# A change to a kernel

A Trainium2 kernel in raw Bass. Each change is traced through the code before it is run; then its result is given, and at the end why.

## The inputs

The reference program's inputs, by name, type and shape:

~~~text
x: float32 [100000, 64]
src: int32 [25000]
dst: int32 [25000]
edge_attr_64: float32 [25000, 64]
L0_gnn_W1: float32 [64, 64]
L0_gnn_b1: float32 [64]
L0_gnn_W2: float32 [64, 64]
L0_gnn_b2: float32 [64]
L1_gnn_W1: float32 [64, 64]
L1_gnn_b1: float32 [64]
L1_gnn_gamma1: float32 [64]
L1_gnn_beta1: float32 [64]
L1_gnn_W2: float32 [64, 64]
L1_gnn_b2: float32 [64]
L1_gnn_gamma2: float32 [64]
L1_gnn_beta2: float32 [64]
L1_gnn_W3: float32 [64, 64]
L1_gnn_b3: float32 [64]
L1_gnn_gamma3: float32 [64]
L1_gnn_beta3: float32 [64]
~~~

## The kernel

This version passes the check below. Parts that the changes do not touch are left out, as marked.

~~~python
import concourse.bass as bass
from concourse import mybir
from contextlib import ExitStack
F32 = mybir.dt.float32
F16 = mybir.dt.float16
I32 = mybir.dt.int32
ACT = mybir.ActivationFunctionType
ALU = mybir.AluOpType
AX = mybir.AxisListType
P = 128
N, E, F = 100000, 25000, 64
HYPER = 3125
EPS = 1e-5
G = 16
# ... lines 15 to 21 stand in the diff
TILES = -(-E // P)
LANES = 7
STEPS = TILES // LANES
EP = TILES * P
PAD_NODE = NP - 1
ROWS2 = TILES - P
HDUMMY = HYPER
HROWS = 26 * P
HW = F + 1
def node_chunks(table, rows=NP):
    return table[0:rows, :].rearrange("(c p g) f -> c p (g f)", p=P, g=G)
def chunk_of(view, c):
    return view[bass.ds(c, 1), :, :].rearrange("a p n -> (a p) n")
class Net:
    def __init__(self, nc, ctx, args):
        self.nc, self.args = nc, args
        def sb(name, shape, dt=F32):
            return ctx.enter_context(nc.sbuf_tensor(name, shape, dt))
        def dram(name, shape, dt=F32):
            return nc.dram_tensor(name, shape, dt, kind="Internal").ap()
        self.passed = ctx.enter_context(nc.semaphore("passed"))
        self.x1 = dram("x1_rows", (NP + P, F))
# ... lines 44 to 46 left out
        self.z = dram("z_units", (NC, P, G // 2 * P))
# ... lines 48 to 61 left out
        self.dinv = sb("dinv", [P, COLS])
        self.far_share = sb("far_share", [P, COLS])
        self.ident = sb("ident", [P, P])
        self.before = sb("before", [P, P])
        self.pair_mean = sb("pair_mean", [P, P])
        self.part = sb("part", [P, 1])
        self.eps = sb("eps", [P, 1])
        self.conv_w = [sb(f"conv_w{i}", [F, F]) for i in range(2)]
        self.conv_b = [sb(f"conv_b{i}", [P, F]) for i in range(2)]
        self.gcn_w = [sb(f"gcn_w{i}", [P, P]) for i in range(3)]
        self.gcn_b = sb("gcn_b", [P, 3])
# ... lines 73 to 75 left out
        self.e2_last = sb("e2_last", [P, F])
# ... lines 77 to 79 left out
class Chain:
    def __init__(self, engine, sem, base=0):
        self.engine, self.sem, self.base, self.n = engine, sem, base, 0
    def __call__(self, instruction):
        self.n += 1
        instruction.then_inc(self.sem, 1)
        self.engine.wait_ge(self.sem, self.base + self.n)
def load_tables(net):
    nc, a = net.nc, net.args
    with ExitStack() as ctx:
        def sb(name, shape, dt=F32):
            return ctx.enter_context(nc.sbuf_tensor(f"load_{name}", shape, dt))
        def sem(name):
            return ctx.enter_context(nc.semaphore(f"load_{name}"))
        names = ["src", "dst", "next"]
        rows = {n: sb(f"{n}_rows", [P, 2, P], I32) for n in names}
# ... lines 96 to 104 left out
        padded, edges_in, rows_ready, cols_ready = sem("padded"), sem("edges_in"), sem("rows_ready"), sem("cols_ready")
        consts_ready, zero_ready = sem("consts_ready"), sem("zero_ready")
        weights_in, copied, zeroed, padded_out = sem("weights_in"), sem("copied"), sem("zeroed"), sem("padded_out")
        flags_ready, flags_out, dve_step, pool_step = sem("flags_ready"), sem("flags_out"), sem("dve_step"), sem("pool_step")
        with nc.Block() as block:
            @block.sync
            def _(sp):
# ... lines 112 to 114 left out
                count = 0
# ... lines 116 to 132 left out
            def _(act):
# ... lines 134 to 137 left out
                for i in range(3):
                    for h in range(2):
                        part = slice(h * F, (h + 1) * F)
# ... lines 141 to 216 left out
def count_nodes(net):
    nc = net.nc
    half = COLS // 2
    with ExitStack() as ctx:
        def sb(name, shape, dt=F32):
            return ctx.enter_context(nc.sbuf_tensor(f"count_{name}", shape, dt))
        def sem(name):
            return ctx.enter_context(nc.semaphore(f"count_{name}"))
# ... lines 225 to 243 left out
        counts = {n: [ctx.enter_context(nc.psum_tensor(f"{n}_count{h}", [P, 512], F32)) for h in range(2)] for n in names}
        iotas_ready, hots_ready, hots_used = sem("iotas_ready"), [sem("hots_ready0"), sem("hots_ready1")], [sem("hots_used0"), sem("hots_used1")]
        light_hot, light_used, counted = sem("light_hot"), sem("light_used"), sem("counted")
# ... lines 247 to 249 left out
        dve_step, earlier_step, degree_ready, root_ready = sem("dve_step"), sem("earlier_step"), sem("degree_ready"), sem("root_ready")
# ... lines 251 to 378 left out
def nodes_to_hyperedges(net, stage, sems):
# ... lines 380 to 382 left out
    with ExitStack() as ctx:
        def sb(name, shape, dt=F32):
            return ctx.enter_context(nc.sbuf_tensor(f"h{stage}_{name}", shape, dt))
        src_i, to_i = sb("src_i", [P, LANES], I32), sb("to_i", [P, LANES], I32)
        got, work, scal = sb("got", [P, LANES, F]), sb("work", [P, LANES, F]), sb("scal", [P, LANES, 2])
        mean, scale = sb("mean", [P, LANES]), sb("scale", [P, LANES])
        msg, summed = sb("msg", [P, LANES, HW]), sb("summed", [P, LANES, HW])
        same = sb("same", [P, LANES, P])
        sums = ctx.enter_context(nc.psum_tensor(f"h{stage}_sums", [P, 512], F32))
        idx_ready, gathered, same_in, act_in, act_out, msg_ready, sums_ready, summed_ready, added = (sems[n][0] for n in
            ("h_idx_ready", "h_gathered", "h_same_in", "h_act_in", "h_act_out", "h_msg_ready", "h_sums_ready", "h_summed_ready", "h_added"))
        dve_step, scal_in = sems["h_dve_step"][stage], sems["h_scal_in"][0]
# ... lines 395 to 400 left out
        def over_features(t, width=F):
            return t.rearrange("p (u o) -> p u o", o=1).broadcast_to([P, LANES, width])
        def over_tiles(t):
            return t.rearrange("p (o f) -> p o f", o=1).broadcast_to([P, LANES, F])
        with nc.Block() as block:
# ... lines 406 to 417 left out
            def _(pool):
                loop, first = light_rounds(pool)
                with loop as i:
                    r = i + first
                    wait_alone(pool, idx_ready, 2 * r + 2, net)
                    for u in range(LANES):
                        at = bass.IndirectOffsetOnAxis(ap=src_i[:, u:u + 1], axis=0)
# ... lines 425 to 476 left out
            def _(pe):
                loop, first = light_rounds(pe)
                with loop as i:
# ... lines 480 to 483 left out
                    for u in range(LANES):
                        last = nc.tensor.matmul(sums[:, u * HW:(u + 1) * HW], same[:, u, :], msg[:, u, :], start=True, stop=True)
                    last.then_inc(sums_ready, 1)
def hyperedges_to_nodes(net, stage, sems):
# ... lines 488 to 491 left out
    with ExitStack() as ctx:
        def sb(name, shape, dt=F32):
            return ctx.enter_context(nc.sbuf_tensor(f"n{stage}_{name}", shape, dt))
        from_i, src_i, to_i = (sb(n, [P, LANES], I32) for n in ("from_i", "src_i", "to_i"))
        src_row = sb("src_row", [P, LANES, P], I32)
        got, last_got, scal = sb("got", [P, LANES, HW]), sb("last_got", [P, HW]), sb("scal", [P, LANES, 2])
        inverse, mean, mean_t, summed = sb("inverse", [P, LANES]), sb("mean", [P, LANES, F]), sb("mean_t", [F, LANES * P]), sb("summed", [P, LANES * F])
        same, earlier = sb("same", [P, LANES, P]), sb("earlier", [P, LANES, P])
        n_earlier, row, dummy = sb("n_earlier", [P, LANES]), sb("row", [P, LANES]), sb("dummy", [P, 1])
        turned = ctx.enter_context(nc.psum_tensor(f"n{stage}_turned", [P, 1024], F32))
        product = ctx.enter_context(nc.psum_tensor(f"n{stage}_product", [P, 512], F32))
        last_in, idx_ready, to_ready, gathered, row_in, row_used = (sems[n][0] for n in
            ("n_last_in", "n_idx_ready", "n_to_ready", "n_gathered", "n_row_in", "n_row_used"))
        mean_ready, turned_ready, mean_t_ready, product_ready, summed_ready, added, scal_in = (sems[n][0] for n in
            ("n_mean_ready", "n_turned_ready", "n_mean_t_ready", "n_product_ready", "n_summed_ready", "n_added", "n_scal_in"))
        dve_step = sems["n_dve_step"][stage]
# ... lines 508 to 516 left out
        with nc.Block() as block:
# ... lines 518 to 546 left out
            def _(dve):
# ... lines 548 to 552 left out
                nc.vector.tensor_scalar(mean[:, 0, :], last_got[:, 0:F], inverse[:, 0:1], None, ALU.mult).then_inc(mean_ready, 1)
                loop, first = light_rounds(dve)
                dve.wait_ge(turned_ready, first + (stage + 1))
                nc.vector.tensor_copy(mean_t[:, 0:P], turned[0:F, 0:P]).then_inc(mean_t_ready, 1)
# ... lines 557 to 559 left out
                with loop as i:
# ... lines 561 to 569 left out
                    step(nc.vector.tensor_tensor(earlier[:, :, :], same[:, :, :],
                                                 net.before[:, :].rearrange("p (o k) -> p o k", o=1).broadcast_to([P, LANES, P]), ALU.mult))
                    step(nc.vector.tensor_reduce(n_earlier[:, :], earlier[:, :, :], AX.X, ALU.add))
                    step(nc.vector.tensor_scalar(n_earlier[:, :], n_earlier[:, :], 0.0, None, ALU.is_equal))
                    step(nc.vector.tensor_scalar(row[:, :], src, dummy[:, :], None, ALU.subtract))
                    step(nc.vector.tensor_tensor(row[:, :], row[:, :], n_earlier[:, :], ALU.mult))
                    nc.vector.tensor_scalar(to_i[:, :], row[:, :], dummy[:, :], None, ALU.add).then_inc(to_ready, 1)
                    dve.wait_ge(gathered, 16 * LANES * r + 16 * LANES)
                    step(nc.vector.tensor_scalar(inverse[:, :], got[:, :, F:HW].rearrange("p u o -> p (u o)"), 1.0, None, ALU.max))
                    step(nc.vector.reciprocal(inverse[:, :], inverse[:, :]))
                    if stage == 1:
                        dve.wait_ge(scal_in, 16 * LANES * i + 16 * LANES)
                        step(nc.vector.tensor_tensor(inverse[:, :], inverse[:, :], scal[:, :, 1:2].rearrange("p u o -> p (u o)"), ALU.mult))
                    step(nc.vector.tensor_tensor(inverse[:, :], inverse[:, :], tiles_of(net.light, i), ALU.mult))
                    nc.vector.tensor_tensor(mean[:, :, :], got[:, :, 0:F], over(inverse[:, :], F), ALU.mult).then_inc(mean_ready, 1)
                    assert step.n == n_steps
                    dve.wait_ge(turned_ready, r + (stage + 2))
                    nc.vector.tensor_copy(mean_t[:, :], turned[0:F, 0:LANES * P]).then_inc(mean_t_ready, 1)
                    dve.wait_ge(product_ready, r + (stage + 2))
                    nc.vector.tensor_copy(summed[:, :], product[:, 0:LANES * F]).then_inc(summed_ready, 1)
            @block.tensor
            def _(pe):
                def through_w(n, tiles, to_sum):
                    pe.wait_ge(mean_ready, n)
                    for u in range(tiles):
                        last = nc.tensor.matmul(turned[0:F, u * P:(u + 1) * P], mean[:, u, :], to_sum(u), start=True, stop=True)
                    last.then_inc(turned_ready, 1)
                    pe.wait_ge(mean_t_ready, n)
                    for u in range(tiles):
                        last = nc.tensor.matmul(product[:, u * F:(u + 1) * F], mean_t[:, u * P:(u + 1) * P],
                                                net.conv_w[stage][:, :], start=True, stop=True)
                    last.then_inc(product_ready, 1)
                loop, first = light_rounds(pe)
                through_w(first + (stage + 1), 1, lambda u: net.ident[:, :])
# ... lines 604 to 609 stand in the diff
        def sb(name, shape, dt=F32):
# ... lines 611 to 696 stand in the diff
        def sb(name, shape, dt=F32):
            return ctx.enter_context(nc.sbuf_tensor(f"e{layer}_{name}", shape, dt))
        B = 2
        src_i = [sb(f"src_i{b}", [P, LANES], I32) for b in range(B)]
        dst_i = [sb(f"dst_i{b}", [P, LANES], I32) for b in range(B)]
        same = [sb(f"same{b}", [P, LANES, P]) for b in range(B)]
        got = [sb(f"got{b}", [P, LANES, F]) for b in range(B)]
        summed = sb("summed", [P, STEPS, LANES * F])
        to_add = [sb(f"to_add{b}", [P, LANES, F]) for b in range(B)]
        sums = [ctx.enter_context(nc.psum_tensor(f"e{layer}_sums{b}", [P, 512], F32)) for b in range(B)]
        src_ready, same_in, gathered, sums_ready, summed_ready, add_ready = (sems[n] for n in
            ("src_ready", "same_in", "gathered", "sums_ready", "summed_ready", "add_ready"))
        added, v_copied = sems["added"], sems["v_copied"][0]
        done = layer * (STEPS // B)
        src_cols = net.src_idx[:, :].rearrange("p (u i) -> p i u", u=LANES)
        dst_cols = net.dst_idx[:, :].rearrange("p (u i) -> p i u", u=LANES)
        with nc.Block() as block:
            @block.sync
            def _(sp):
                sp.dma_start(net.v[0:NP, :].rearrange("(a b) f -> a (b f)", b=64),
                             net.y.rearrange("(a b) f -> a (b f)", b=64)).then_inc(v_copied, 16)
                with sp.Fori(0, STEPS // B) as i:
                    for b in range(B):
                        sp.wait_ge(sums_ready[b], done + i)
                        sp.dma_start(same[b][:, :, :].rearrange("p u k -> p (u k)"),
                                     chunk_of(net.same_dst, i * B + b)).then_inc(same_in[b], 16)
            @block.gpsimd
            def _(pool):
                unsorted = pool.value_load(net.bounds[0:1, 1:2], min_val=0, max_val=1)
                with pool.Fori(0, STEPS // B) as i:
                    for b in range(B):
                        pool.wait_ge(src_ready[b], done + i + 1)
                        wait_alone(pool, sums_ready[b], done + i, net)
# ... lines 730 to 733 left out
                pool.wait_ge(v_copied, 16 * layer + 16)
                with pool.Fori(0, STEPS // B) as i:
                    for b in range(B):
                        pool.wait_ge(add_ready[b], 2 * (done + i) + 2)
                        for u in range(LANES):
                            before = 16 * STEPS * layer + 32 * i + 16 * (b + (u > 0))
                            pool.wait_ge(added[u - 1], before * unsorted)
                            wait_alone(pool, added[u], 16 * STEPS * layer + 32 * i + 16 * b, net)
# ... lines 742 to 745 left out
                for u in range(LANES):
                    pool.wait_ge(added[u], 16 * STEPS * (layer + 1))
            @block.vector
            def _(dve):
                with dve.Fori(0, STEPS // B) as i:
                    for b in range(B):
                        wait_alone(dve, gathered[b], 16 * LANES * (done + i), net)
                        nc.vector.tensor_copy(src_i[b][:, :], src_cols[:, bass.ds(i * B + b, 1), :].rearrange("p a u -> p (a u)")
                                              ).then_inc(src_ready[b], 1)
                    for b in range(B):
                        dve.wait_ge(sums_ready[b], done + i + 1)
                        nc.vector.tensor_copy(summed[:, bass.ds(i * B + b, 1), :].rearrange("p a n -> p (a n)"),
                                              sums[b][:, 0:LANES * F]).then_inc(summed_ready[b], 1)
                for b in range(B):
                    dve.wait_ge(summed_ready[b], done + STEPS // B)
                def stage_adds(b, at):
                    nc.vector.tensor_copy(dst_i[b][:, :], dst_cols[:, bass.ds(at, 1), :].rearrange("p a u -> p (a u)")
                                          ).then_inc(add_ready[b], 1)
                    nc.vector.tensor_copy(to_add[b][:, :, :].rearrange("p u f -> p (u f)"),
                                          summed[:, bass.ds(at, 1), :].rearrange("p a n -> p (a n)")).then_inc(add_ready[b], 1)
                for b in range(B):
                    stage_adds(b, b)
                with dve.Fori(1, STEPS // B) as i:
                    for b in range(B):
                        for u in range(LANES - 1):
                            dve.wait_ge(added[u], 16 * STEPS * layer + 32 * i + 16 * (b - 1))
                        wait_alone(dve, added[LANES - 1], 16 * STEPS * layer + 32 * i + 16 * (b - 1), net)
                        stage_adds(b, i * B + b)
            @block.tensor
            def _(pe):
                with pe.Fori(0, STEPS // B) as i:
                    for b in range(B):
                        pe.wait_ge(same_in[b], 16 * (done + i) + 16)
                        pe.wait_ge(gathered[b], 16 * LANES * (done + i) + 16 * LANES)
                        pe.wait_ge(summed_ready[b], done + i)
                        for u in range(LANES):
# ... lines 782 to 888 stand in the diff
        def sb(name, shape, dt=F32):
            return ctx.enter_context(nc.sbuf_tensor(f"f{layer}_{name}", shape, dt))
        mv, moments, mean, var, square, root = sb("mv", [P, 2]), sb("moments", [P, 2]), sb("mean", [P, 1]), sb("var", [P, 1]), sb("square", [P, 1]), sb("root", [P, 1])
        mixed = ctx.enter_context(nc.psum_tensor(f"f{layer}_mixed", [P, 512], F32))
        moments_ready, mixed_ready, var_ready, root_ready, dve_step = (sems[n][0] for n in
            ("moments_ready", "mixed_ready", "var_ready", "root_ready", "factor_step"))
        with nc.Block() as block:
            @block.vector
            def _(dve):
                step = Chain(dve, dve_step, layer * 8)
                step(nc.vector.bn_aggr(mv[:, :], stats[:, :, :].rearrange("p c s -> p (c s)")))
                step(nc.vector.tensor_copy(moments[:, 0:1], mv[:, 0:1]))
                nc.vector.scalar_tensor_tensor(out=moments[:, 1:2], in0=mv[:, 0:1], scalar=mv[:, 0:1], in1=mv[:, 1:2],
                                               op0=ALU.mult, op1=ALU.add).then_inc(moments_ready, 1)
                dve.wait_ge(mixed_ready, layer + 1)
                step(nc.vector.tensor_copy(mean[:, :], mixed[:, 0:1]))
                step(nc.vector.tensor_tensor(square[:, :], mean[:, :], mean[:, :], ALU.mult))
                nc.vector.tensor_tensor(var[:, :], mixed[:, 1:2], square[:, :], ALU.subtract).then_inc(var_ready, 1)
                dve.wait_ge(root_ready, layer + 1)
                step(nc.vector.reciprocal(root[:, :], root[:, :]))
                step(nc.vector.tensor_tensor(factor[:, :], root[:, :], net.gamma[:, layer:layer + 1], ALU.mult))
                step(nc.vector.tensor_tensor(offset[:, :], mean[:, :], factor[:, :], ALU.mult))
                step(nc.vector.tensor_tensor(offset[:, :], net.beta[:, layer:layer + 1], offset[:, :], ALU.subtract))
                assert step.n == 8
            @block.tensor
            def _(pe):
                pe.wait_ge(moments_ready, layer + 1)
                nc.tensor.matmul(mixed[:, 0:2], net.pair_mean[:, :], moments[:, :], start=True, stop=True).then_inc(mixed_ready, 1)
            @block.scalar
            def _(act):
                act.wait_ge(var_ready, layer + 1)
# ... lines 920 to 1001 stand in the diff
                    elif not (isinstance(c, int) and c == NC - 1):
                        pool.dma_start(chunk_of(out_chunks, c), flat).then_inc(stored[k], 16)
                    else:
                        tail = out[(NC - 1) * CHUNK:N, :].rearrange("(p g) f -> p (g f)", g=G)
# ... lines 1006 to 1014 stand in the diff
        def sems(names, n):
            return {name: [ctx.enter_context(nc.semaphore(f"{name}{k}")) for k in range(n)] for name in names}
        load_tables(net)
        count_nodes(net)
        conv_sems = sems(("h_idx_ready", "h_gathered", "h_same_in", "h_act_in", "h_act_out", "h_msg_ready", "h_sums_ready",
                          "h_summed_ready", "h_added", "h_scal_in", "n_last_in", "n_idx_ready", "n_to_ready", "n_gathered",
                          "n_row_in", "n_row_used", "n_mean_ready", "n_turned_ready", "n_mean_t_ready", "n_product_ready",
                          "n_summed_ready", "n_added", "n_scal_in"), 1) | sems(("h_dve_step", "n_dve_step"), 2)
        for stage in range(2):
            nodes_to_hyperedges(net, stage, conv_sems)
            hyperedges_to_nodes(net, stage, conv_sems)
        norm_nodes(net)
        stats = ctx.enter_context(nc.sbuf_tensor("stats", [P, 2 * NC, 6], F32))
        factor = ctx.enter_context(nc.sbuf_tensor("factor", [P, 1], F32))
# ... lines 1029 to 1036 stand in the diff
            with nc.sbuf_tensor(f"z_kept{layer}", [P, KEPT * G * F], F32) as z_kept:
                transform(net, layer, node_sems, stats, z_kept)
                batch_norm_factors(net, layer, factor_sems, stats, factor, offset)
                normalise(net, layer, norm_sems, factor, offset, out, z_kept)
_INS = ["x", "src", "dst", "L0_gnn_W1", "L0_gnn_b1", "L0_gnn_W2", "L0_gnn_b2"] + [
    f"L1_gnn_{n}{i}" for i in (1, 2, 3) for n in ("W", "b", "gamma", "beta")]
def kernel(**inputs):
    import numpy as np
# ... lines 1045 to 1055 left out
~~~

## The check

Each version is built for the chip and then run in the instruction-level simulator with its race detector on. The run must end, and the outputs must be finite and agree with the reference within bounds. A version can fail by a data race, a semaphore race, a deadlock, NaN or inf, wrong values, a read of memory that it has not written, or a refusal by the build. The simulator fills memory that was never written with NaN and refuses most reads of bytes that still belong to an earlier tile.

## Change 1, to the kernel above

~~~diff
--- before.py
+++ after.py
@@ -15,7 +15,9 @@
 CHUNK = P * G
 NC = -(-N // CHUNK)
 NP = NC * CHUNK
+SLOTS = 4
 KEPT = 36
+SPILLED = (-(-(NC - KEPT) // 2), (NC - KEPT) // 2)
 TAIL_P = (N - (NC - 1) * CHUNK) // G
 COLS = NC * G
 DUMMY = NP
@@ -604,6 +606,27 @@
                 with loop as i:
                     r = i + first
                     through_w(r + (stage + 2), LANES, lambda u: same[:, u, :])
+def chunk_ticks(engine, *stages):
+    last_lag = max(lag for _, lag in stages)
+    turn = KEPT // SLOTS
+    def ticks(i, at, k_range=range(SLOTS)):
+        for k in k_range:
+            for step, lag in stages:
+                n = SLOTS * at + k - lag
+                if 0 <= n < NC:
+                    step(SLOTS * i + (k - lag), n % SLOTS, i + (n // SLOTS - at), n < KEPT)
+    ticks(0, 0)
+    with engine.Fori(1, turn) as i:
+        ticks(i, turn - 1)
+    ticks(turn, turn)
+    with engine.Fori(turn + 1, NC // SLOTS) as i:
+        ticks(i, turn + 1)
+    ticks(NC // SLOTS, NC // SLOTS, range(1 + last_lag))
+def wait_chunks(engine, sem, before, chunks):
+    if not isinstance(chunks, int) or chunks > 0:
+        engine.wait_ge(sem, chunks + before)
+def slot_rounds(k):
+    return NC // SLOTS + (k < NC % SLOTS)
 def norm_nodes(net):
     nc = net.nc
     with ExitStack() as ctx:
@@ -611,86 +634,88 @@
             return ctx.enter_context(nc.sbuf_tensor(f"ln_{name}", shape, dt))
         def sem(name):
             return ctx.enter_context(nc.semaphore(f"ln_{name}"))
-        S = 2
         bias = sb("bias", [P, G, F])
-        xt = [sb(f"xt{k}", [P, G, F]) for k in range(S)]
-        far = [sb(f"far{k}", [P, G, F]) for k in range(S)]
-        dev = [sb(f"dev{k}", [P, G, F]) for k in range(S)]
-        sq = [sb(f"sq{k}", [P, G, F]) for k in range(S)]
-        h = [sb(f"h{k}", [P, G, F]) for k in range(S)]
-        mean = [sb(f"mean{k}", [P, G]) for k in range(S)]
-        var = [sb(f"var{k}", [P, G]) for k in range(S)]
-        scale = [sb(f"scale{k}", [P, G]) for k in range(S)]
-        bias_ready = sem("bias_ready")
-        loaded, far_ready, far_step, x_ready, dev_ready, sq_ready = ([sem(f"{n}{k}") for k in range(S)] for n in
-            ("loaded", "far_ready", "far_step", "x_ready", "dev_ready", "sq_ready"))
-        var_ready, root_ready, scaled, h_ready, stored = ([sem(f"{n}{k}") for k in range(S)] for n in
-            ("var_ready", "root_ready", "scaled", "h_ready", "stored"))
-        dve_step = [sem(f"dve_step{k}") for k in range(S)]
+        xt, far, dev, h = ([sb(f"{n}{k}", [P, G, F]) for k in range(SLOTS)] for n in ("xt", "far", "dev", "h"))
+        sq = [sb(f"sq{k}", [P, G, F]) for k in range(2)]
+        mean, var, scale = ([sb(f"{n}{k}", [P, G]) for k in range(SLOTS)] for n in ("mean", "var", "scale"))
+        far_ready, far_added, x_ready, mean_ready, dev_ready, sq_ready, var_ready, root_ready, scale_ready, h_ready, dve_step = (
+            sem(n) for n in ("far_ready", "far_added", "x_ready", "mean_ready", "dev_ready", "sq_ready", "var_ready",
+                             "root_ready", "scale_ready", "h_ready", "dve_step"))
+        loaded, x_stored, y_stored = ([sem(f"{n}{k}") for k in range(SLOTS)] for n in ("loaded", "x_stored", "y_stored"))
         x1, y = node_chunks(net.x1), node_chunks(net.y)
         def over_features(t):
             return t.rearrange("p (g o) -> p g o", o=1).broadcast_to([P, G, F])
+        def over_nodes(t):
+            return t.rearrange("p (o f) -> p o f", o=1).broadcast_to([P, G, F])
         def flat(t):
             return t[:, :, :].rearrange("p g f -> p (g f)")
-        def rounds(engine, body):
-            with engine.Fori(0, NC // S) as i:
-                for k in range(S):
-                    body(i, k, i * S + k)
-            body(NC // S, 0, NC - 1)
         with nc.Block() as block:
             @block.sync
             def _(sp):
-                def body(i, k, c):
-                    sp.wait_ge(stored[k], 32 * i)
+                def load(c, k, i, kept):
+                    sp.wait_ge(x_stored[k], 16 * i)
+                    wait_chunks(sp, dev_ready, 0, c - (SLOTS - 1))
                     sp.dma_start(flat(xt[k]), chunk_of(x1, c)).then_inc(loaded[k], 16)
-                rounds(sp, body)
+                def store(c, k, i, kept):
+                    sp.wait_ge(x_ready, c + 1)
+                    sp.dma_start(chunk_of(x1, c), flat(xt[k])).then_inc(x_stored[k], 16)
+                chunk_ticks(sp, (load, 0), (store, 2))
+                for k in range(SLOTS):
+                    sp.wait_ge(x_stored[k], 16 * slot_rounds(k))
             @block.gpsimd
             def _(pool):
-                nc.gpsimd.tensor_copy(bias[:, :, :], net.conv_b[1][:, :].rearrange("p (o f) -> p o f", o=1).broadcast_to([P, G, F])).then_inc(bias_ready, 1)
-                pool.wait_ge(bias_ready, 1)
-                def body(i, k, c):
-                    pool.wait_ge(x_ready[k], i)
+                def far_row(c, k, i, kept):
+                    wait_chunks(pool, x_ready, 0, c - (SLOTS - 1))
                     nc.gpsimd.tensor_tensor(far[k][:, :, :], over_features(net.far_share[:, bass.ds(c * G, G)]),
-                                            net.e2_last[:, :].rearrange("p (o f) -> p o f", o=1).broadcast_to([P, G, F]),
-                                            ALU.mult).then_inc(far_step[k], 1)
-                    pool.wait_ge(far_step[k], i + 1)
-                    nc.gpsimd.tensor_tensor(far[k][:, :, :], far[k][:, :, :], bias[:, :, :], ALU.add).then_inc(far_ready[k], 1)
-                rounds(pool, body)
+                                            over_nodes(net.e2_last[:, :]), ALU.mult).then_inc(far_ready, 1)
+                def deviation(c, k, i, kept):
+                    pool.wait_ge(mean_ready, c + 1)
+                    wait_chunks(pool, h_ready, 0, c - (SLOTS - 1))
+                    nc.gpsimd.tensor_tensor(dev[k][:, :, :], xt[k][:, :, :], over_features(mean[k][:, :]), ALU.subtract).then_inc(dev_ready, 1)
+                chunk_ticks(pool, (far_row, 0), (deviation, 1))
             @block.vector
             def _(dve):
-                def body(i, k, c):
-                    step = Chain(dve, dve_step[k], i * 3)
+                nc.vector.tensor_copy(bias[:, :, :], over_nodes(net.conv_b[1][:, :])).then_inc(dve_step, 1)
+                dve.wait_ge(dve_step, 1)
+                def add(c, k, i, kept):
+                    step = Chain(dve, dve_step, c * 2 + 1)
+                    dve.wait_ge(far_ready, c + 1)
+                    nc.vector.tensor_tensor(far[k][:, :, :], far[k][:, :, :], bias[:, :, :], ALU.add).then_inc(far_added, 1)
+                    dve.wait_ge(far_added, c + 1)
                     dve.wait_ge(loaded[k], 16 * i + 16)
-                    dve.wait_ge(far_ready[k], i + 1)
-                    nc.vector.tensor_tensor(xt[k][:, :, :], xt[k][:, :, :], far[k][:, :, :], ALU.add).then_inc(x_ready[k], 1)
-                    dve.wait_ge(x_ready[k], i + 1)
+                    nc.vector.tensor_tensor(xt[k][:, :, :], xt[k][:, :, :], far[k][:, :, :], ALU.add).then_inc(x_ready, 1)
+                    dve.wait_ge(x_ready, c + 1)
                     step(nc.vector.tensor_reduce(mean[k][:, :], xt[k][:, :, :], AX.X, ALU.add))
-                    step(nc.vector.tensor_scalar(mean[k][:, :], mean[k][:, :], 1.0 / F, None, ALU.mult))
-                    nc.vector.tensor_tensor(dev[k][:, :, :], xt[k][:, :, :], over_features(mean[k][:, :]), ALU.subtract).then_inc(dev_ready[k], 1)
-                    dve.wait_ge(sq_ready[k], i + 1)
-                    nc.vector.tensor_reduce(var[k][:, :], sq[k][:, :, :], AX.X, ALU.add).then_inc(var_ready[k], 1)
-                    dve.wait_ge(root_ready[k], i + 1)
+                    nc.vector.tensor_scalar(mean[k][:, :], mean[k][:, :], 1.0 / F, None, ALU.mult).then_inc(mean_ready, 1)
+                def variance(c, k, i, kept):
+                    dve.wait_ge(sq_ready, c + 1)
+                    nc.vector.tensor_reduce(var[k][:, :], sq[k % 2][:, :, :], AX.X, ALU.add).then_inc(var_ready, 1)
+                def scales(c, k, i, kept):
+                    step = Chain(dve, dve_step, c * 2 + 2)
+                    dve.wait_ge(root_ready, c + 1)
                     step(nc.vector.reciprocal(scale[k][:, :], scale[k][:, :]))
-                    nc.vector.tensor_tensor(scale[k][:, :], scale[k][:, :], net.dinv[:, bass.ds(c * G, G)], ALU.mult).then_inc(scaled[k], 1)
-                    dve.wait_ge(scaled[k], 2 * i + 1)
-                    nc.vector.tensor_tensor(dev[k][:, :, :], dev[k][:, :, :], over_features(scale[k][:, :]), ALU.mult).then_inc(scaled[k], 1)
-                rounds(dve, body)
+                    nc.vector.tensor_tensor(scale[k][:, :], scale[k][:, :], net.dinv[:, bass.ds(c * G, G)], ALU.mult).then_inc(scale_ready, 1)
+                chunk_ticks(dve, (add, 0), (variance, 2), (scales, 3))
             @block.scalar
             def _(act):
-                def body(i, k, c):
-                    act.wait_ge(dev_ready[k], i + 1)
-                    nc.scalar.activation(sq[k][:, :, :], dev[k][:, :, :], ACT.Square).then_inc(sq_ready[k], 1)
-                    act.wait_ge(var_ready[k], i + 1)
-                    nc.scalar.activation(scale[k][:, :], var[k][:, :], ACT.Sqrt, bias=net.eps[:, :], scale=1.0 / F).then_inc(root_ready[k], 1)
-                    act.wait_ge(scaled[k], 2 * i + 2)
-                    act.wait_ge(stored[k], 32 * i)
-                    nc.scalar.activation(h[k][:, :, :], dev[k][:, :, :], ACT.Relu).then_inc(h_ready[k], 1)
-                    act.dma_start(chunk_of(x1, c), flat(xt[k])).then_inc(stored[k], 16)
-                    act.wait_ge(h_ready[k], i + 1)
-                    act.dma_start(chunk_of(y, c), flat(h[k])).then_inc(stored[k], 16)
-                rounds(act, body)
-                act.wait_ge(stored[0], 32 * (NC // S + 1))
-                act.wait_ge(stored[1], 32 * (NC // S))
+                def square(c, k, i, kept):
+                    act.wait_ge(dev_ready, c + 1)
+                    wait_chunks(act, var_ready, 0, c - 1)
+                    nc.scalar.activation(sq[k % 2][:, :, :], dev[k][:, :, :], ACT.Square).then_inc(sq_ready, 1)
+                def root(c, k, i, kept):
+                    act.wait_ge(var_ready, c + 1)
+                    nc.scalar.activation(scale[k][:, :], var[k][:, :], ACT.Sqrt, bias=net.eps[:, :], scale=1.0 / F).then_inc(root_ready, 1)
+                def relu(c, k, i, kept):
+                    act.wait_ge(scale_ready, c + 1)
+                    act.wait_ge(y_stored[k], 16 * i)
+                    for g in range(G):
+                        last = nc.scalar.activation(h[k][:, g, :], dev[k][:, g, :], ACT.Relu, scale=scale[k][:, g:g + 1])
+                    last.then_inc(h_ready, 1)
+                    act.wait_ge(h_ready, c + 1)
+                    act.dma_start(chunk_of(y, c), flat(h[k])).then_inc(y_stored[k], 16)
+                chunk_ticks(act, (square, 1), (root, 2), (relu, 3))
+                for k in range(SLOTS):
+                    act.wait_ge(y_stored[k], 16 * slot_rounds(k))
 def add_edges(net, layer, sems):
     nc = net.nc
     with ExitStack() as ctx:
@@ -782,107 +807,90 @@
                             last = nc.tensor.matmul(sums[b][:, u * F:(u + 1) * F], same[b][:, u, :], got[b][:, u, :],
                                                     start=True, stop=True)
                         last.then_inc(sums_ready[b], 1)
-def lead_and_lag(engine, done, lead, lag):
-    lead(0, 0, done[0], True)
-    for start, stop, kept in ((0, KEPT // 2, True), (KEPT // 2, NC // 2, False)):
-        with engine.Fori(start, stop) as i:
-            lead(2 * i + 1, 1, i + done[1], kept)
-            lag(2 * i, 0, i + done[0], kept)
-            lead(2 * i + 2, 0, i + (done[0] + 1), kept)
-            lag(2 * i + 1, 1, i + done[1], kept)
-    lag(NC - 1, 0, NC // 2 + done[0], False)
 def transform(net, layer, sems, stats, z_kept):
     nc = net.nc
-    S = 2
     with ExitStack() as ctx:
         def sb(name, shape, dt=F32):
             return ctx.enter_context(nc.sbuf_tensor(f"t{layer}_{name}", shape, dt))
-        rows = [sb(f"rows{k}", [P, G, F]) for k in range(S)]
-        scaled = [sb(f"scaled{k}", [P, G, F]) for k in range(S)]
-        turned = [sb(f"turned{k}", [P, G * F]) for k in range(S)]
-        z_out = [sb(f"z_out{k}", [P, G * F]) for k in range(S)]
-        t_ps = [ctx.enter_context(nc.psum_tensor(f"t{layer}_t_ps{k}", [P, G * F], F32)) for k in range(S)]
-        m_ps = [ctx.enter_context(nc.psum_tensor(f"t{layer}_m_ps{k}", [P, G * F], F32)) for k in range(S)]
-        loaded, scaled_ready, t_ready, turned_ready, m_ready, z_ready, counted, z_stored = (sems[n] for n in
-            ("loaded", "scaled_ready", "t_ready", "turned_ready", "m_ready", "z_ready", "counted", "z_stored"))
+        rows = [sb(f"rows{k}", [P, G, F]) for k in range(SLOTS)]
+        turned = [sb(f"turned{k}", [P, G * F]) for k in range(2)]
+        z_out = [sb(f"z_out{k}", [P, G * F]) for k in range(2)]
+        t_ps = [ctx.enter_context(nc.psum_tensor(f"t{layer}_t_ps{k}", [P, G * F], F32)) for k in range(2)]
+        m_ps = [ctx.enter_context(nc.psum_tensor(f"t{layer}_m_ps{k}", [P, G * F], F32)) for k in range(2)]
+        scaled_ready, t_ready, turned_ready, m_ready, z_ready, counted = (sems[n][0] for n in
+            ("scaled_ready", "t_ready", "turned_ready", "m_ready", "z_ready", "counted"))
+        loaded, z_stored = sems["loaded"], sems["z_stored"]
         v = node_chunks(net.v)
-        done = [layer * (NC // S + 1), layer * (NC // S)]
-        out_done = [layer * ((NC - KEPT) // S + 1), layer * ((NC - KEPT) // S)]
+        chunks, halves = layer * NC, 2 * layer * NC
         def z_half(c, k, h, kept):
             if kept:
                 return z_kept[:, bass.ds(c * (G * F) + h * 512, 512)]
-            return z_out[k][:, h * 512:(h + 1) * 512]
+            return z_out[k % 2][:, h * 512:(h + 1) * 512]
         with nc.Block() as block:
             @block.sync
             def _(sp):
-                def load(c, k, r):
-                    sp.wait_ge(scaled_ready[k], r)
+                def load(c, k, i, kept):
+                    wait_chunks(sp, t_ready, halves, 2 * (c - (SLOTS - 1)))
                     sp.dma_start(rows[k][:, :, :].rearrange("p g f -> p (g f)"), chunk_of(v, c)).then_inc(loaded[k], 16)
-                with sp.Fori(0, NC // S) as i:
-                    for k in range(S):
-                        load(i * S + k, k, i + done[k])
-                load(NC - 1, 0, NC // S + done[0])
+                chunk_ticks(sp, (load, 0))
             @block.gpsimd
             def _(pool):
-                def store(c, k, r):
-                    pool.wait_ge(z_ready[k], 2 * r + 2)
-                    pool.dma_start(chunk_of(net.z, c), z_out[k][:, :]).then_inc(z_stored[k], 16)
-                with pool.Fori(KEPT // S, NC // S) as i:
-                    for k in range(S):
-                        store(i * S + k, k, i + done[k])
-                store(NC - 1, 0, NC // S + done[0])
-                for k in range(S):
-                    pool.wait_ge(z_stored[k], 16 * (out_done[k] + (NC - KEPT) // S + (k == 0)))
+                def store(c, k, i, kept):
+                    if not kept:
+                        pool.wait_ge(z_ready, 2 * c + (halves + 2))
+                        pool.dma_start(chunk_of(net.z, c), z_out[k % 2][:, :]).then_inc(z_stored[k % 2], 16)
+                chunk_ticks(pool, (store, 0))
+                for k in range(2):
+                    pool.wait_ge(z_stored[k], 16 * SPILLED[k] * (layer + 1))
             @block.vector
             def _(dve):
-                def scale(c, k, r, kept):
-                    dve.wait_ge(loaded[k], 16 * r + 16)
-                    dve.wait_ge(t_ready[k], 2 * r)
-                    nc.vector.tensor_tensor(scaled[k][:, :, :], rows[k][:, :, :],
+                def scale(c, k, i, kept):
+                    dve.wait_ge(loaded[k], 16 * (i + layer * slot_rounds(k)) + 16)
+                    nc.vector.tensor_tensor(rows[k][:, :, :], rows[k][:, :, :],
                                             net.dinv[:, bass.ds(c * G, G)].rearrange("p (g o) -> p g o", o=1).broadcast_to([P, G, F]),
-                                            ALU.mult).then_inc(scaled_ready[k], 1)
-                def count(c, k, r, kept):
+                                            ALU.mult).then_inc(scaled_ready, 1)
+                def count(c, k, i, kept):
                     for h in range(2):
-                        dve.wait_ge(z_ready[k], 2 * r + (h + 1))
+                        dve.wait_ge(z_ready, 2 * c + (halves + h + 1))
                         unit = z_half(c, k, h, kept)
                         if isinstance(c, int) and c == NC - 1:
                             unit = unit.rearrange("q (j p) -> q j p", p=P)[:, :, 0:TAIL_P]
-                        nc.vector.bn_stats(stats[:, bass.ds(2 * c + h, 1), :].rearrange("p a s -> p (a s)"), unit).then_inc(counted[k], 1)
-                lead_and_lag(dve, done, scale, count)
+                        nc.vector.bn_stats(stats[:, bass.ds(2 * c + h, 1), :].rearrange("p a s -> p (a s)"), unit).then_inc(counted, 1)
+                chunk_ticks(dve, (scale, 0), (count, 3))
             @block.tensor
             def _(pe):
-                def turn(c, k, r, kept):
-                    pe.wait_ge(scaled_ready[k], r + 1)
-                    pe.wait_ge(turned_ready[k], 2 * r)
+                def turn(c, k, i, kept):
+                    pe.wait_ge(scaled_ready, c + (chunks + 1))
+                    wait_chunks(pe, turned_ready, halves, 2 * (c - 1))
                     for j in range(G // 2):
-                        t = nc.tensor.transpose(t_ps[k][:, j * P:(j + 1) * P],
-                                                scaled[k][:, 2 * j:2 * j + 2, :].rearrange("p g f -> p (g f)"), net.ident[:, :])
+                        t = nc.tensor.transpose(t_ps[k % 2][:, j * P:(j + 1) * P],
+                                                rows[k][:, 2 * j:2 * j + 2, :].rearrange("p g f -> p (g f)"), net.ident[:, :])
                         if j % 4 == 3:
-                            t.then_inc(t_ready[k], 1)
-                def product(c, k, r, kept):
+                            t.then_inc(t_ready, 1)
+                def product(c, k, i, kept):
+                    wait_chunks(pe, z_ready, halves, 2 * (c - 1))
                     for h in range(2):
-                        pe.wait_ge(turned_ready[k], 2 * r + (h + 1))
-                        pe.wait_ge(z_ready[k], 2 * r)
-                        nc.tensor.matmul(m_ps[k][:, h * 512:(h + 1) * 512], net.gcn_w[layer][:, :],
-                                         turned[k][:, h * 512:(h + 1) * 512], start=True, stop=True).then_inc(m_ready[k], 1)
-                lead_and_lag(pe, done, turn, product)
+                        pe.wait_ge(turned_ready, 2 * c + (halves + h + 1))
+                        nc.tensor.matmul(m_ps[k % 2][:, h * 512:(h + 1) * 512], net.gcn_w[layer][:, :],
+                                         turned[k % 2][:, h * 512:(h + 1) * 512], start=True, stop=True).then_inc(m_ready, 1)
+                chunk_ticks(pe, (turn, 0), (product, 1))
             @block.scalar
             def _(act):
-                def copy(c, k, r, kept):
+                def copy(c, k, i, kept):
+                    wait_chunks(act, m_ready, halves, 2 * (c - 1))
                     for h in range(2):
                         part = slice(h * 512, (h + 1) * 512)
-                        act.wait_ge(t_ready[k], 2 * r + (h + 1))
-                        act.wait_ge(m_ready[k], 2 * r)
-                        nc.scalar.activation(turned[k][:, part], t_ps[k][:, part], ACT.Copy).then_inc(turned_ready[k], 1)
-                def relu(c, k, r, kept):
+                        act.wait_ge(t_ready, 2 * c + (halves + h + 1))
+                        nc.scalar.activation(turned[k % 2][:, part], t_ps[k % 2][:, part], ACT.Copy).then_inc(turned_ready, 1)
+                def relu(c, k, i, kept):
+                    if not kept:
+                        wait_chunks(act, counted, halves, 2 * (c - 1))
+                        act.wait_ge(z_stored[k % 2], 16 * (2 * i + k // 2 - KEPT // 2 + layer * SPILLED[k % 2]))
                     for h in range(2):
-                        act.wait_ge(m_ready[k], 2 * r + (h + 1))
-                        if not kept:
-                            act.wait_ge(counted[k], 2 * r)
-                            act.wait_ge(z_stored[k], 16 * (r - done[k] - KEPT // S + out_done[k]))
-                        nc.scalar.activation(z_half(c, k, h, kept), m_ps[k][:, h * 512:(h + 1) * 512], ACT.Relu,
-                                             bias=net.gcn_b[:, layer:layer + 1]).then_inc(z_ready[k], 1)
-                lead_and_lag(act, done, copy, relu)
+                        act.wait_ge(m_ready, 2 * c + (halves + h + 1))
+                        nc.scalar.activation(z_half(c, k, h, kept), m_ps[k % 2][:, h * 512:(h + 1) * 512], ACT.Relu,
+                                             bias=net.gcn_b[:, layer:layer + 1]).then_inc(z_ready, 1)
+                chunk_ticks(act, (copy, 0), (relu, 1))
 def batch_norm_factors(net, layer, sems, stats, factor, offset):
     nc = net.nc
     with ExitStack() as ctx:
@@ -920,82 +928,67 @@
                 nc.scalar.activation(root[:, :], var[:, :], ACT.Sqrt, bias=net.eps[:, :]).then_inc(root_ready, 1)
 def normalise(net, layer, sems, factor, offset, out, z_kept):
     nc = net.nc
-    S = 2
     final = layer == 2
     with ExitStack() as ctx:
         def sb(name, shape, dt=F32):
             return ctx.enter_context(nc.sbuf_tensor(f"b{layer}_{name}", shape, dt))
-        z_in = [sb(f"z_in{k}", [P, G * F]) for k in range(S)]
-        normed = [sb(f"normed{k}", [P, G * F]) for k in range(S)]
-        rows = [sb(f"rows{k}", [P, G, F]) for k in range(S)]
-        res = [sb(f"res{k}", [P, G, F]) for k in range(S)] if final else None
-        ps = [ctx.enter_context(nc.psum_tensor(f"b{layer}_ps{k}", [P, G * F], F32)) for k in range(S)]
-        z_loaded, normed_ready, t_ready, rows_ready, stored, res_in = (sems[n] for n in
-            ("z_loaded", "normed_ready", "b_t_ready", "rows_ready", "stored", "res_in"))
-        done = [layer * (NC // S + 1), layer * (NC // S)]
-        in_done = [layer * ((NC - KEPT) // S + 1), layer * ((NC - KEPT) // S)]
+        z_in = [sb(f"z_in{k}", [P, G * F]) for k in range(2)]
+        normed = [sb(f"normed{k}", [P, G * F]) for k in range(2)]
+        rows = [sb(f"rows{k}", [P, G, F]) for k in range(SLOTS)]
+        ps = [ctx.enter_context(nc.psum_tensor(f"b{layer}_ps{k}", [P, G * F], F32)) for k in range(SLOTS)]
+        normed_ready, t_ready, rows_ready = (sems[n][0] for n in ("normed_ready", "b_t_ready", "rows_ready"))
+        z_loaded, stored, x_in = sems["z_loaded"], sems["stored"], sems["x_in"]
         y, x1 = node_chunks(net.y), node_chunks(net.x1)
         out_chunks = node_chunks(out, (NC - 1) * CHUNK)
-        def rounds(engine, body):
-            for start, stop, kept in ((0, KEPT // 2, True), (KEPT // 2, NC // 2, False)):
-                with engine.Fori(start, stop) as i:
-                    for k in range(S):
-                        body(i * S + k, k, i + done[k], kept)
-            body(NC - 1, 0, NC // S + done[0], False)
+        chunks = layer * NC
         with nc.Block() as block:
             @block.sync
             def _(sp):
-                def load(c, k, r, kept):
+                def load(c, k, i, kept):
                     if not kept:
-                        sp.wait_ge(normed_ready[k], r)
-                        sp.dma_start(z_in[k][:, :], chunk_of(net.z, c)).then_inc(z_loaded[k], 16)
+                        wait_chunks(sp, normed_ready, chunks, c - 1)
+                        sp.dma_start(z_in[k % 2][:, :], chunk_of(net.z, c)).then_inc(z_loaded[k % 2], 16)
                     if final:
-                        sp.wait_ge(rows_ready[k], r)
-                        sp.dma_start(res[k][:, :, :].rearrange("p g f -> p (g f)"), chunk_of(x1, c)).then_inc(res_in[k], 16)
-                if final:
-                    rounds(sp, load)
-                else:
-                    with sp.Fori(KEPT // S, NC // S) as i:
-                        for k in range(S):
-                            load(i * S + k, k, i + done[k], False)
-                    load(NC - 1, 0, NC // S + done[0], False)
+                        sp.wait_ge(stored[k], 16 * (i + layer * slot_rounds(k)))
+                        sp.dma_start(rows[k][:, :, :].rearrange("p g f -> p (g f)"), chunk_of(x1, c)).then_inc(x_in[k], 16)
+                chunk_ticks(sp, (load, 0))
             @block.scalar
             def _(act):
-                def norm(c, k, r, kept):
+                def norm(c, k, i, kept):
+                    wait_chunks(act, t_ready, chunks, c - 1)
                     if not kept:
-                        act.wait_ge(z_loaded[k], 16 * (r - done[k] - KEPT // S + in_done[k]) + 16)
-                    act.wait_ge(t_ready[k], r)
-                    z = z_kept[:, bass.ds(c * (G * F), G * F)] if kept else z_in[k][:, :]
-                    nc.scalar.activation(normed[k][:, :], z, ACT.Identity, bias=offset[:, :], scale=factor[:, :]
-                                         ).then_inc(normed_ready[k], 1)
-                rounds(act, norm)
+                        act.wait_ge(z_loaded[k % 2], 16 * (2 * i + k // 2 - KEPT // 2 + layer * SPILLED[k % 2]) + 16)
+                    z = z_kept[:, bass.ds(c * (G * F), G * F)] if kept else z_in[k % 2][:, :]
+                    nc.scalar.activation(normed[k % 2][:, :], z, ACT.Identity, bias=offset[:, :], scale=factor[:, :]
+                                         ).then_inc(normed_ready, 1)
+                chunk_ticks(act, (norm, 0))
             @block.tensor
             def _(pe):
-                def turn(c, k, r, kept):
-                    pe.wait_ge(normed_ready[k], r + 1)
-                    pe.wait_ge(rows_ready[k], r)
+                def turn(c, k, i, kept):
+                    pe.wait_ge(normed_ready, c + (chunks + 1))
+                    wait_chunks(pe, rows_ready, chunks, c - (SLOTS - 1))
                     for j in range(G // 2):
-                        t = nc.tensor.transpose(ps[k][:, j * P:(j + 1) * P], normed[k][:, j * P:(j + 1) * P], net.ident[:, :])
-                    t.then_inc(t_ready[k], 1)
-                rounds(pe, turn)
+                        t = nc.tensor.transpose(ps[k][:, j * P:(j + 1) * P], normed[k % 2][:, j * P:(j + 1) * P], net.ident[:, :])
+                    t.then_inc(t_ready, 1)
+                chunk_ticks(pe, (turn, 0))
             @block.vector
             def _(dve):
-                def finish(c, k, r, kept):
-                    dve.wait_ge(t_ready[k], r + 1)
-                    dve.wait_ge(stored[k], 16 * r)
+                def finish(c, k, i, kept):
+                    dve.wait_ge(t_ready, c + (chunks + 1))
                     got = ps[k][:, :].rearrange("p (g f) -> p g f", g=G)
                     if final:
-                        dve.wait_ge(res_in[k], 16 * (r - done[k]) + 16)
-                        nc.vector.tensor_tensor(rows[k][:, :, :], got, res[k][:, :, :], ALU.add).then_inc(rows_ready[k], 1)
+                        dve.wait_ge(x_in[k], 16 * i + 16)
+                        nc.vector.tensor_tensor(rows[k][:, :, :], got, rows[k][:, :, :], ALU.add).then_inc(rows_ready, 1)
                     else:
+                        dve.wait_ge(stored[k], 16 * (i + layer * slot_rounds(k)))
                         nc.vector.tensor_tensor(rows[k][:, :, :], got,
                                                 net.dinv[:, bass.ds(c * G, G)].rearrange("p (g o) -> p g o", o=1).broadcast_to([P, G, F]),
-                                                ALU.mult).then_inc(rows_ready[k], 1)
-                rounds(dve, finish)
+                                                ALU.mult).then_inc(rows_ready, 1)
+                chunk_ticks(dve, (finish, 0))
             @block.gpsimd
             def _(pool):
-                def store(c, k, r, kept):
-                    pool.wait_ge(rows_ready[k], r + 1)
+                def store(c, k, i, kept):
+                    pool.wait_ge(rows_ready, c + (chunks + 1))
                     flat = rows[k][:, :, :].rearrange("p g f -> p (g f)")
                     if not final:
                         pool.dma_start(chunk_of(y, c), flat).then_inc(stored[k], 16)
@@ -1006,9 +999,9 @@
                         cut = TAIL_P // 16 * 16
                         pool.dma_start(tail[0:cut, :], flat[0:cut, :]).then_inc(stored[k], 16)
                         pool.dma_start(tail[cut:TAIL_P, :], flat[cut:TAIL_P, :]).then_inc(stored[k], 16)
-                rounds(pool, store)
-                pool.wait_ge(stored[0], 16 * (done[0] + NC // S + 1 + final))
-                pool.wait_ge(stored[1], 16 * (done[1] + NC // S))
+                chunk_ticks(pool, (store, 0))
+                for k in range(SLOTS):
+                    pool.wait_ge(stored[k], 16 * (slot_rounds(k) * (layer + 1) + (final and k == 0)))
 def build_network(nc, args, out, upto=99):
     with ExitStack() as ctx:
         net = Net(nc, ctx, args)
@@ -1029,8 +1022,9 @@
         offset = ctx.enter_context(nc.sbuf_tensor("offset", [P, 1], F32))
         edge_sems = sems(("src_ready", "same_in", "gathered", "sums_ready", "summed_ready", "add_ready"), 2)
         edge_sems |= sems(("added",), LANES) | sems(("v_copied",), 1)
-        node_sems = sems(("loaded", "scaled_ready", "t_ready", "turned_ready", "m_ready", "z_ready", "counted", "z_stored"), 2)
-        norm_sems = sems(("z_loaded", "normed_ready", "b_t_ready", "rows_ready", "stored", "res_in"), 2)
+        node_sems = sems(("scaled_ready", "t_ready", "turned_ready", "m_ready", "z_ready", "counted"), 1)
+        node_sems |= sems(("z_stored",), 2) | sems(("loaded",), SLOTS)
+        norm_sems = sems(("normed_ready", "b_t_ready", "rows_ready"), 1) | sems(("z_loaded",), 2) | sems(("stored", "x_in"), SLOTS)
         factor_sems = sems(("moments_ready", "mixed_ready", "var_ready", "root_ready", "factor_step"), 1)
         for layer in range(3):
             add_edges(net, layer, edge_sems)
~~~

### Trace

1. Hunks in order.
- Constants: `SLOTS = 4`, `SPILLED`. CHUNK = 2048, NC = 49, SPILLED = (7, 6).
- New helpers `chunk_ticks`, `wait_chunks`, `slot_rounds` (13, 12, 12, 12).
- `norm_nodes`: 4 slots for xt, far, dev, h, mean, var, scale; 2 for sq; single counting semaphores; bias work moves to DVE, deviation to GpSimd, the x1 store to SP; Relu takes a per-group scale.
- `lead_and_lag` removed; `transform`: `scaled` removed, `rows` scaled in place in 4 slots, PSUM still 2+2 tiles.
- `normalise`: `res` removed, x1 loaded into `rows`, `ps` grows to 4 tiles.
- The final `stored` waits and the semaphore lists change.

2. `chunk_ticks` coverage. turn = 9. Ticks: at 0 (0..3), loop i = 1..8 (4..35), static 9 (36..39), loop i = 10..11 (40..47), tail from 48 over `range(1 + last_lag)`. With lag 3 the tail ticks 48..51 yield chunks 45..48, so every stage visits 0..48 once. In the first loop n is at most 35, so kept; in the second n is at least 37, not kept; tick 9 decides per n. The round passed is c // 4: for c = 4i − 1, n = 31, slot 3, round i + (7 − 8) = i − 1. Right.

3. Negative waits? Static `chunks` ≤ 0 is skipped by `wait_chunks`. In loops c is at least 4 − 3 = 1 for lag 3, and those stages use c + 1, 2c + 2, or 16·round with round ≥ 0. For lag 0, c − 3 ≥ 1; for lag 1, c ≥ 3, so `h_ready` c − 3 ≥ 0. None go negative.

4. PSUM. `normalise`: [P, 1024] fp32 is 4 KiB, 2 banks, times 4 = 8 banks, exactly the 16 KiB the Trainium skill gives in "PSUM — Partial Sum Buffer". `transform` also takes 4 × 2 = 8. The GpSimd ops read SBUF only. SBUF in `transform`: old 8 tiles of 4 KiB, new 4+2+2 = 8; `normalise` is also 8. `norm_nodes` grows from 11 to 19 tiles, 76 KiB, without `z_kept` (144 KiB) alive.

5. `dve_step` in `norm_nodes`. The bias copy makes it 1. Order on DVE per tick t: add(t), variance(t−2), scales(t−3), each Chain stepping once. add(c) waits for 2c + 2, scales(c) for 2c + 3. These bases fit an order add(c), scales(c), but scales lags by 3.
- add(0): value 2, waits 2. Met.
- add(1): value 3, waits 4. No scales has run at ticks 0..2.
Only DVE increments `dve_step`, and DVE now sits on `wait_ge(dve_step, 4)` with the value at 3. Is there another increment in tick 0 or 1? In tick 0 variance has n = −2 and scales n = −3, both skipped; in tick 1 n = −1 and −2, skipped. Inside add, the far add increments `far_added`, the x add `x_ready`, the mean scaling `mean_ready`; only the `tensor_reduce` goes through `step`. Chain: base = 1·2 + 1 = 3, n = 1, so `wait_ge(sem, 4)`. The next increment would be add(2)'s reduce, which comes after this wait in the same stream. DVE blocks for ever at chunk 1.

6. Is a race met before that point? What runs up to the block:
- Pool far_row(0): writes far[0] from `far_share` and `e2_last`, produced in earlier blocks. DVE waits `far_ready` ≥ 1; bias is ordered by `dve_step` ≥ 1. The far add is followed by the `far_added` wait, the x add by `loaded[0]` ≥ 16 before and `x_ready` after.
- Pool order: far_row(0), far_row(1), deviation(0) on `mean_ready` ≥ 1, far_row(2), deviation(1) on `mean_ready` ≥ 2, which never comes. deviation(0) reads xt[0] and mean[0], both behind DVE's waits and the `mean_ready` increment.
- SP: loads 0, 1, 2, store(0) on `x_ready` ≥ 1, load 3, store(1) on `x_ready` ≥ 2 (met, since the x add of chunk 1 precedes the reduce), load 4 needs `x_stored[0]` ≥ 16 and `dev_ready` ≥ 1, both met, so xt[0] is rewritten after the store, the deviation and the reduce (behind `mean_ready`). store(2) needs `x_ready` ≥ 3 and blocks. Each store writes x1 chunk c after that chunk's load has completed, via `loaded` then `x_ready`.
- ACT: square(0) on `dev_ready` ≥ 1, then square(1) on `dev_ready` ≥ 2 blocks.
Each semaphore here has a single incrementing engine or one DMA in flight per slot, so no wait can be met by mixed increments. Every access before the stall is ordered.

7. Rest of `norm_nodes`, briefly. relu(g) applies `scale[k][:, g:g+1]` before Relu, matching the old product then Relu; a [P,1] fp32 SBUF scale pointer is a legal ACT operand. sq[k % 2] reuse waits `var_ready` ≥ c − 1, variance of c − 2. In later ticks the `dve_step` bases would stay mismatched: scales(0) would leave the value at 6 while waiting for 3, so its wait would pass without covering its own reciprocal. That point is unreachable.

8. `transform`. load(c) waits `t_ready` ≥ halves + 2(c − 3), both halves of c − 4 transposed, freeing rows[k]. `loaded[k]` base is layer · slot_rounds(k), consistent. Spilled chunk 36: k = 0, round 9, wait 16(18 + 0 − 18) = 0; chunk 38: k = 2, 16·1, the store of 36. Chunk 48: round 12, 16·6, six earlier even stores (36..46). Final total 7 and 6 matches SPILLED. relu(36) waits `counted` ≥ 70, count(34), which DVE issues at tick 37 after scale(37), whose load needs only `t_ready` of chunk 33. No cycle there. Pool and SP loop bodies with `kept` true emit nothing; how the builder treats an empty `Fori` is not printed.

9. `normalise`. turn(c) waits `rows_ready` ≥ c − 3 to free ps[k]; norm(c) waits `t_ready` ≥ c − 1 to free normed[k % 2]. In the final layer the x1 load into rows[k] waits `stored[k]` for the previous round, and finish waits `x_in[k]`. Chunk 48 has k = 0 and two tail DMAs, matching `final and k == 0`. Counts agree.

10. Weighing. The stall in step 5 holds on every schedule and falls in `norm_nodes`, before any `transform` or `normalise` runs; step 6 found nothing unordered ahead of it. The space totals fit, so a build refusal is the lesser possibility, tied only to unprinted builder handling. The version is expected to deadlock at DVE's `wait_ge(dve_step, 4)` in add(1).

Verdict before the run: it deadlocks (chance of passing: 2 in 100).

### Result

The version deadlocked.

~~~text
DeadlockException: Deadlock detected!
simulate(): machine quiescent with 12 timeline(s) still parked — deadlock:
  Core 0: DVE waits for an instruction of its own.
  The program has branches, so an instruction said to be still to come may never run.
  Core 0: DVE is stuck at I-2153 (TensorScalarPtr, kernel.py:689): ln_dve_step (Sem172) is 3 and must be >= 4. DVE I-2160 (TensorReduce, kernel.py:688) would add 1, but comes 4 instructions after this wait, on the same engine; 31 more instructions would add to it.
  Core 0: PE is stuck at I-3075 (EventSemaphore): barrier_Pool_Activation_PE_DVE_SP_release (Sem97) is 0 and must be >= 1. PL I-3082 (EventSemaphore, just before kernel.py:750) would add 4, but comes 69 instructions after I-1966, where PL is stuck; 12 more instructions would add to it.
  Core 0: ACT is stuc
~~~

## Trying a fix

Step 5 found it: DVE's I-2153 holds `ln_dve_step` at 3 against 4, inside add(1); the message is cut at ACT. Each Chain base must count the steps before it despite the lag, tail included. One semaphore per stage supplies that; `factor_step` counts correctly.

~~~diff
--- before.py
+++ after.py
@@ -642,4 +642,5 @@
             sem(n) for n in ("far_ready", "far_added", "x_ready", "mean_ready", "dev_ready", "sq_ready", "var_ready",
                              "root_ready", "scale_ready", "h_ready", "dve_step"))
+        scale_step = sem("scale_step")
         loaded, x_stored, y_stored = ([sem(f"{n}{k}") for k in range(SLOTS)] for n in ("loaded", "x_stored", "y_stored"))
         x1, y = node_chunks(net.x1), node_chunks(net.y)
@@ -679,5 +680,5 @@
                 dve.wait_ge(dve_step, 1)
                 def add(c, k, i, kept):
-                    step = Chain(dve, dve_step, c * 2 + 1)
+                    step = Chain(dve, dve_step, c + 1)
                     dve.wait_ge(far_ready, c + 1)
                     nc.vector.tensor_tensor(far[k][:, :, :], far[k][:, :, :], bias[:, :, :], ALU.add).then_inc(far_added, 1)
@@ -692,5 +693,5 @@
                     nc.vector.tensor_reduce(var[k][:, :], sq[k % 2][:, :, :], AX.X, ALU.add).then_inc(var_ready, 1)
                 def scales(c, k, i, kept):
-                    step = Chain(dve, dve_step, c * 2 + 2)
+                    step = Chain(dve, scale_step, c)
                     dve.wait_ge(root_ready, c + 1)
                     step(nc.vector.reciprocal(scale[k][:, :], scale[k][:, :]))
~~~

add(c) now waits for c + 2 on `dve_step`, the bias copy plus c + 1 reductions; scales(c) waits for c + 1 on `scale_step`, its own reciprocal included. Both hold through the tail. One more semaphore is taken; with `ln_dve_step` at Sem172 the 256 likely suffice. The remaining risk is a fault in later ticks, `transform` or `normalise`, none of which has run; their counts and slot waits agree on paper. Chance of passing: 83 in 100.

The patched version passed the check.

The run confirms the forecast that both waits hold through the tail, and the counts it left to paper, in the simulator; the patched version was not run on a chip. This cures the fault: each stage waits on its own count. It gives up one more semaphore and no part of the change. No hunk was tested alone, so none is proven alone; the printed code shows no other such base.

## Why change 1 failed

The rule comes from the code: a `Chain` base must equal the increments of its semaphore issued before it in that engine's order. The kernel before the change was protected by a `dve_step[k]` per slot with three steps in one body, base `i * 3`. The code settles that a chip would hang too, since the wait can never be met (not run).

The trace in hindsight. Step 5 decided it and holds. One clause of step 8 is false where it stands: in `transform` the SP `load` does not test `kept` and issues a DMA for every chunk, so only the Pool loop body is empty there; the empty SP body is in `normalise`, in the layers that are not final. The second fault, in step 7 (scales(0) waiting for 3 with the value at 6), is gone in the patched version, which moves scales to `scale_step`; it was never reached, being behind the stall. Steps 8 and 10 left open the build's handling of an empty `Fori` body: the failing version built and ran, so the build accepts it, and the patched version keeps `transform` and `normalise` unchanged and passes, which bears out the counts of steps 8 and 9 for the simulator. Step 6 took the writers of `far_share` and `e2_last` from left-out lines.

To carry over. When stages that share one counting semaphore on an engine are given different lags in a software pipeline, recount each wait value against the increments actually issued before it: in the first ticks, where the lagged stages are skipped, in the steady ticks and in the tail. A value too high hangs the engine on an increment of its own that comes later; one too low lets the wait pass without covering its own step.
